# A change to a kernel

A Trainium2 kernel in raw Bass. Each change is traced through the code before it is run; then its result is given, and at the end why.

## The inputs

The reference program's inputs, by name, type and shape:

~~~text
L0_attn_x: float32 [4, 1024, 128]
L0_attn_norm_w: float32 [128]
L0_attn_in_proj_w: float32 [512, 128]
L0_attn_conv_w: float32 [256, 4]
L0_attn_conv_b: float32 [256]
L0_attn_x_proj_w: float32 [48, 256]
L0_attn_dt_proj_w: float32 [256, 16]
L0_attn_dt_proj_b: float32 [256]
L0_attn_A_log: float32 [256, 16]
L0_attn_D: float32 [256]
L0_attn_out_proj_w: float32 [128, 256]
L0_attn_norm_f_w: float32 [128]
L0_ffn_W1: float32 [8, 128, 512]
L0_ffn_b1: float32 [8, 512]
L0_ffn_W2: float32 [8, 512, 128]
L0_ffn_b2: float32 [8, 128]
L0_ffn_gate_W: float32 [128, 8]
L0_ffn_shared_W: float32 [128, 128]
L0_ffn_shared_b: float32 [128]
L0_ffn_gamma: float32 [128]
L0_ffn_beta: float32 [128]
L1_attn_Wq: float32 [16, 128, 8]
L1_attn_bq: float32 [16, 8]
L1_attn_Wk: float32 [16, 128, 8]
L1_attn_bk: float32 [16, 8]
L1_attn_Wv: float32 [16, 128, 8]
L1_attn_bv: float32 [16, 8]
L1_attn_Wo: float32 [128, 128]
L1_attn_bo: float32 [128]
L1_ffn_router_w: float32 [128, 64]
L1_ffn_w1: float32 [64, 128, 128]
L1_ffn_w2: float32 [64, 64, 128]
~~~

## The kernel

This version passes the check below. Parts that the changes do not touch are left out, as marked.

~~~python
from contextlib import ExitStack
import numpy as np
import concourse.bass as bass
from concourse import mybir
F32 = mybir.dt.float32
F32R = mybir.dt.float32r
BF16 = mybir.dt.bfloat16
I32 = mybir.dt.int32
U32 = mybir.dt.uint32
ALU = mybir.AluOpType
ACT = mybir.ActivationFunctionType
AX = mybir.AxisListType
# ... lines 13 to 41 left out
        for lo in range(0, rows.shape[0], step):
# ... lines 43 to 45 left out
def mamba_front(nc, io, keep):
    XN, U, DT, G, XT = keep["XN"], keep["U"], keep["DT"], keep["G"], keep["XT"]
    with ExitStack() as ctx:
        sb = lambda n, s, d=F32: ctx.enter_context(nc.sbuf_tensor("a_" + n, s, d))
        sem = lambda n: ctx.enter_context(nc.semaphore(n))
# ... lines 51 to 93 left out
        s_g = sem("a_bc_split")
# ... lines 95 to 106 left out
        keep["used"] += [s_w, s_zero, s_id, s_xp, *s_x, s_sq, s_ms, s_lnr, s_r, s_xn, s_xps, s_xb, s_tap, s_cv, s_u,
                         s_wp, s_wc, s_bcps, s_hi, s_g, s_dtps, s_abs, s_rel, s_e, s_l, s_t, s_t1, s_t2, s_c, s_low, s_sel, s_own]
        ctx.enter_context(nc.allow_non_contiguous_dma(reason="small per-feature vectors"))
# ... lines 110 to 220 left out
        def _(dve):
# ... lines 222 to 259 left out
            def softplus(i, k):
                dve.wait_ge(s_hi, i + 1)
                nc.vector.scalar_tensor_tensor(out=chunk(G, i), in0=chunk(G, i).bitcast(F32), scalar=low[:, 0:1],
                                               in1=ps_bc[k][:], op0=ALU.mult, op1=ALU.add).then_inc(s_g, 1)
# ... lines 264 to 278 left out
        def _(pe):
# ... lines 280 to 307 left out
            def x_proj(i, k):
                pe.wait_ge(s_u, i * 2 + 2)
                if past(i):
                    pe.wait_ge(s_g, i - 1)
# ... lines 312 to 321 left out
def mamba_scan(nc, io, keep):
# ... lines 323 to 327 left out
    with ExitStack() as ctx:
        sb = lambda n, s, d=F32: ctx.enter_context(nc.sbuf_tensor("s_" + n, s, d))
        sem = lambda n: ctx.enter_context(nc.semaphore(n))
# ... lines 331 to 367 left out
        ctx.enter_context(nc.allow_non_contiguous_dma(reason="small per-feature vectors"))
# ... lines 369 to 555 left out
def mamba_back(nc, io, keep):
    XN, U, XT, X1 = keep["XN"], keep["U"], keep["XT"], keep["X1"]
    ones, ident, eps = keep["ones"], keep["ident"], keep["eps"]
    with ExitStack() as ctx:
        sb = lambda n, s, d=F32: ctx.enter_context(nc.sbuf_tensor("k_" + n, s, d))
        def sem(n):
            keep["used_too"].append(ctx.enter_context(nc.semaphore("k_" + n)))
# ... lines 563 to 574 left out
        s_z, s_sz, s_g, s_ce, s_o, s_t, s_sq, s_m = (sem(n) for n in (
# ... lines 576 to 578 left out
        ctx.enter_context(nc.allow_non_contiguous_dma(reason="small per-feature vectors"))
# ... lines 580 to 624 left out
        def _(dve):
            nc.vector.tensor_tensor(centre[:], ident[:], ones[:], ALU.subtract).then_inc(s_ce, 1)
            with dve.Fori(0, NCH) as i:
                for c in range(2):
                    dve.wait_ge(s_sz, i * 2 + c + 1)
                    nc.vector.tensor_tensor(chunk2(U, c, i), chunk2(U, c, i), chunk2(SZ, c, i), ALU.mult).then_inc(s_g, 1)
            dve.wait_ge(s_w, 48)
            def residual(i, k):
                dve.wait_ge(s_o, i + 1)
                nc.vector.tensor_tensor(chunk(X1, i), ps_o[k][:], chunk(XT, i), ALU.add).then_inc(s_t, 1)
            def rms_norm(i, k):
                dve.wait_ge(s_r, i + 1)
                dve.wait_ge(s_sq, i + 1)
                nc.vector.scalar_tensor_tensor(out=chunk(X1, i), in0=chunk(X1, i), scalar=norm_w[:, 0:1],
                                               in1=R[:, k, :], op0=ALU.mult, op1=ALU.mult).then_inc(s_n, 1)
                dve.wait_ge(s_n, i + 1)
                nc.vector.tensor_tensor(chunk(X1, i), chunk(X1, i), chunk(XT, i), ALU.add).then_inc(s_x, 1)
            def layer_norm(i, k):
                dve.wait_ge(s_r2, i + 1)
                nc.vector.tensor_tensor(chunk(X1, i), ps_c[k][:], R2[:, k, :], ALU.mult).then_inc(s_f, 1)
            pipeline((2, rms_norm), (0, residual), (4, layer_norm))
        @block.tensor
        def _(pe):
            pe.wait_ge(s_w, 48)
            def z_proj(i, k):
                for c in range(2):
                    if past(i):
                        pe.wait_ge(s_sz, i * 2 + c - 3)
                    nc.tensor.matmul(ps_z[k][c][:], z_w[:, c * P:(c + 1) * P], chunk(XN, i), start=True, stop=True).then_inc(s_z, 1)
            twos(pe, NCH, z_proj)
            pe.wait_ge(s_ce, 1)
            def out_proj(i, k):
                pe.wait_ge(s_g, i * 2 + 2)
                if i >= 2:
                    pe.wait_ge(s_t, i - 1)
                for c in range(2):
                    mm = nc.tensor.matmul(ps_o[k][:], out_w[:, c, :], chunk2(U, c, i), start=c == 0, stop=c == 1)
                mm.then_inc(s_o, 1)
            def mean_square(i, k):
                pe.wait_ge(s_sq, i + 1)
                if i >= 2:
                    pe.wait_ge(s_ln, i - 1)
                nc.tensor.matmul(ps_m[k][:], ones[:], SQ[:, k, :], start=True, stop=True).then_inc(s_m, 1)
            def centred(i, k):
                pe.wait_ge(s_x, i + 1)
                if i >= 2:
                    pe.wait_ge(s_f, i - 1)
                nc.tensor.matmul(ps_c[k][:], centre[:], chunk(X1, i), start=True, stop=True).then_inc(s_c, 1)
            def variance(i, k):
                pe.wait_ge(s_q2, i + 1)
                if i >= 2:
                    pe.wait_ge(s_l2, i - 1)
                nc.tensor.matmul(ps_v[k][:], ones[:], SQ2[:, k, :], start=True, stop=True).then_inc(s_v, 1)
            pipeline((0, out_proj), (2, mean_square), (3, centred), (4, variance))
def mamba(nc, io, keep):
    with ExitStack() as ctx:
        sb = lambda n, s, d=F32: ctx.enter_context(nc.sbuf_tensor("m_" + n, s, d))
        own = dict(keep, used=[], back_w=(sb("z_w", [P, D_IN]), sb("out_w", [P, 2, P]), sb("norm_f_w", [P, 1])), XT=sb("XT", [P, T]), XN=sb("XN", [P, T]), U=sb("U", [P, 2, T]))
        with ExitStack() as inner:
            sb = lambda n, s, d=F32: inner.enter_context(nc.sbuf_tensor("m_" + n, s, d))
            own.update(DT=sb("DT", [P, 2, T]), G=sb("G", [P, T], F32R), selw=sb("selw", [P, 2 * NST, P // 4]))
            mamba_front(nc, io, own)
            mamba_scan(nc, io, own)
        mamba_back(nc, io, own)
NT = T // P
PER = CH // P
E0 = 8
HID = 512
HM = HID // P
BIG = 1e30
GROUPS = ((0, 8), (8, 24), (24, 32))
NGR = len(GROUPS)
GBLK = [2 * (hi - lo) + E0 - 1 for lo, hi in GROUPS]
KMAX = max(hi - lo for lo, hi in GROUPS)
QUADS = [(g, j, min(PER, GBLK[g] - j)) for g in range(NGR) for j in range(0, GBLK[g], PER)]
NQ = len(QUADS)
FIRSTB = [sum(n for _, _, n in QUADS[:q]) for q in range(NQ + 1)]
NBLK = FIRSTB[NQ]
QOF = [q for q in range(NQ) for _ in range(QUADS[q][2])]
GQ = [[q for q in range(NQ) if QUADS[q][0] == g] for g in range(NGR)]
GOF = [next(g for g, (lo, hi) in enumerate(GROUPS) if lo <= t < hi) for t in range(NT)]
RW = 6
RXS = 3
RY = 3
# ... lines 709 to 714 stand in the diff
def row_wide(ap, n):
    return ap.unsqueeze(1).broadcast_to([ap.shape[0], n, ap.shape[1]])
def turns(q, ring):
    return q // ring + 1
def projection_weights(keep):
    flat = keep["over"][:].rearrange("p t e -> p (t e)")
    return [flat[:, j * P:(j + 1) * P] for j in range(3)], flat[:, 3 * P:3 * P + 2], flat[:, 4 * P:5 * P]
def ffn(nc, io, keep):
    X1, X2, X2t, ident = keep["X1"], keep["X2"], keep["X2t"], keep["ident"]
    xs, s_xz = keep["xs"], keep["s_xz"]
    ys = [nc.dram_tensor(f"expert_rows_out{g}", [GBLK[g] * P, P], F32).ap() for g in range(NGR)]
    with ExitStack() as ctx:
        sb = lambda n, s, d=F32: ctx.enter_context(nc.sbuf_tensor("f_" + n, s, d))
        def sem(n):
            keep["used_too"].append(ctx.enter_context(nc.semaphore("f_" + n)))
            return keep["used_too"][-1]
        bank = lambda n: ctx.enter_context(nc.psum_tensor("f_" + n, [P, CH], F32))
        ACC = X2t
        X1t = sb("X1t", [P, NT, P])
        gate_w = keep["gate_w"]
        sh_w = sb("sh_w", [P, P])
        sh_b = sb("sh_b", [P, P])
        b2big = sb("b2big", [P, NT // 2, P])
        gamma = sb("gamma", [P, P])
        beta = sb("beta", [P, P])
        L = sb("L", [P, NT, E0])
        iota_i = sb("iota_i", [P, NT, E0], I32)
        iota = sb("iota", [P, NT, E0])
        oh = sb("oh", [P, 2, NT, E0])
        top = sb("top", [P, 2, NT])
        idx = sb("idx", [P, 2, NT])
        wt = sb("wt", [P, 3, NT])
        comb = sb("comb", [P, NT, E0])
        combT = sb("combT", [P, 2, P])
        trif = sb("trif", [P, P])
        tri = sb("tri", [P, P], BF16)
        onesb = sb("onesb", [P, P], BF16)
        sizes = [GROUPS[hi - 1][1] - GROUPS[lo][0] for lo, hi in PARTS_OF]
        by_part = lambda n, shape, d=F32: [sb(f"{n}{p}", shape(nt), d) for p, nt in enumerate(sizes)]
        eq = by_part("eq", lambda nt: [P, nt, E0])
        M = by_part("M", lambda nt: [P, E0 * nt], BF16)
        reset = by_part("reset", lambda nt: [P, E0, nt])
        reset_e = sb("reset_e", [P, NGR, E0])
        seen = by_part("seen", lambda nt: [P, E0, nt])
        pos = by_part("pos", lambda nt: [P, E0, nt])
        steps_i = sb("steps_i", [P, KMAX], I32)
        steps = sb("steps", [P, KMAX])
        more = sb("more", [P, NGR, E0, KMAX])
        nblk = sb("nblk", [P, NGR * E0])
        ends = sb("ends", [P, NGR * E0])
        begins = sb("begins", [P, NGR * E0])
        prod = by_part("prod", lambda nt: [P, 2, nt, E0])
        slot = by_part("slot", lambda nt: [P, 2, nt])
        idx_s = sb("idx_s", [P, 2, NT], I32)
        blk_i = sb("blk_i", [1, max(GBLK)], I32)
        blk = sb("blk", [1, max(GBLK)])
        ended = sb("ended", [1, NBLK, E0])
        eidf = sb("eidf", [1, NBLK])
        eid = sb("eid", [1, NBLK], I32)
        w1 = sb("w1", [P, RW, HID])
        w2 = sb("w2", [P, E0, HM * P])
        b1 = sb("b1", [P, RW, HM])
        XS = sb("XS", [P, RXS, PER, P])
        XT = sb("XT", [P, 2, CH])
        HT = sb("HT", [P, RH, HM, P])
        YB = sb("YB", [P, RY, PER, P])
        YG = sb("YG", [P, RG, 2, P])
        stats = sb("stats", [P, NT, 6])
        mv = sb("mv", [P, NT, 2])
        rstd = sb("rstd", [P, NT])
        ps_h = [bank(f"ps_h{m}") for m in range(RH)]
        ps_r = bank("ps_r")
        ps_y = [bank(f"ps_y{k}") for k in range(2)]
        ps_t = [bank(f"ps_t{k}") for k in range(2)]
        s_w2 = sem("w2_loaded")
        s_w, s_b2, s_z, s_k, s_lg, s_sh, s_tr = (sem(n) for n in (
            "weights", "b2_loaded", "b2_zeroed", "constants", "logits", "shared", "x_turned"))
        s_l, s_gelu, s_x1t, s_rt, s_d, s_exp, s_m, s_rk = (sem(n) for n in (
            "logits_copied", "shared_gelu", "x_token_major", "route", "difference", "gate_exp", "mask", "ranks"))
        s_ix, s_ei, s_cb, s_ct, s_ctc, s_b2m, s_a0 = (sem(n) for n in (
            "slots", "block_experts", "comb", "comb_t", "comb_t_copied", "b2_sum", "acc_begun"))
        s_sc = keep["s_dispatched"]
        s_xl = [sem(f"rows_loaded{r}") for r in range(RXS)]
        s_ew = [sem(f"expert_weights{r}") for r in range(RW)]
        s_ys = [sem(f"rows_stored{r}") for r in range(RY)]
        s_g = keep["s_gathered"]
        s_xt, s_xc, s_h, s_ht, s_y, s_yc = (sem(n) for n in (
            "rows_turned", "rows_copied", "hidden", "hidden_gelu", "expert_out", "out_copied"))
        s_add, s_ln, s_v, s_sq, s_fin, s_x2, s_x2c = (sem(n) for n in (
            "rows_added", "norm", "variance", "root", "x2_token_major", "x2_transposed", "x2_copied"))
        ctx.enter_context(nc.allow_non_contiguous_dma(reason="small per-feature vectors"))
        block = ctx.enter_context(nc.Block())
        view = lambda a: a[:].rearrange("p e t -> p t e")
        part_of = lambda k: 0 if QUADS[QOF[k]][0] < PARTS_OF[0][1] else 1
        @block.sync
        def _(sp):
            for dst, src in (
                (sh_w[:], io["sh_w"]),
                (sh_b[:], io["sh_b"].rearrange("(a n) -> a n", a=1).broadcast_to([P, P])),
                (gamma[:], io["gamma"].rearrange("(a n) -> a n", a=1).broadcast_to([P, P])),
                (beta[:], io["beta"].rearrange("(a n) -> a n", a=1).broadcast_to([P, P])),
            ):
                sp.dma_start(dst, src).then_inc(s_w, 16)
            for e in range(E0):
                sp.dma_start(w2[:, e, :].rearrange("p (m n) -> p m n", n=P), io["W2"][e].rearrange("(m p) n -> p m n", p=P)).then_inc(s_w2, 16)
            sp.wait_ge(s_z, 1)
            for t in range(NT // 2):
                sp.dma_start(b2big[t * E0:(t + 1) * E0, t, :], io["b2"]).then_inc(s_b2, 16)
            def rows_in(q):
                g, j, n = QUADS[q]
                if j == 0:
                    sp.wait_ge(s_sc[g], 16 * 2 * (GROUPS[g][1] - GROUPS[g][0]))
                if q >= RXS:
                    sp.wait_ge(s_xt, q - RXS + 1)
                sp.dma_start(XS[:, q % RXS, 0:n, :], xs[g][j * P:(j + n) * P, :].rearrange("(a p) n -> p a n", p=P)).then_inc(s_xl[q % RXS], 16)
            def weights(k):
                if k >= RW:
                    sp.wait_ge(s_y, k - RW + 1)
                r = k % RW
                if k == FIRSTB[GQ[1][0]]:
                    sp.wait_ge(s_ei, 2)
                one_e = bass.ds(sp.value_load(eid[0:1, k:k + 1], min_val=0, max_val=E0 - 1), 1)
                sp.dma_start(w1[:, r, :], io["W1"][one_e].rearrange("a p n -> p (a n)")).then_inc(s_ew[r], 16)
                sp.dma_start(b1[:, r, :], io["b1T"][one_e].rearrange("a p m -> p (a m)")).then_inc(s_ew[r], 16)
            sp.wait_ge(s_ei, 1)
            for k in range(RW):
                weights(k)
            rows_in(0)
            rows_in(1)
            for q in range(NQ):
                for k in range(max(FIRSTB[q], RW), FIRSTB[q + 1]):
                    weights(k)
                if q + 2 < NQ:
                    rows_in(q + 2)
            w, bias, v_b = projection_weights(keep)
            for dst, src in (
                [(w[j], io[n]) for j, n in enumerate(("Wq", "Wk", "Wv"))]
                + [(bias[:, j:j + 1], io[n].rearrange("h (k a) -> (h k) a", a=1)) for j, n in enumerate(("bq", "bk"))]
                + [(v_b, io["bv"].rearrange("(a h) k -> a (h k)", a=1).broadcast_to([P, P]))]
            ):
                sp.dma_start(dst, src).then_inc(keep["s_pw"], 16)
        @block.gpsimd
        def _(pool):
            nc.gpsimd.iota(iota_i[:], pattern=[[0, NT], [1, E0]], base=0, channel_multiplier=0).then_inc(s_k, 1)
            nc.gpsimd.memset(trif[:], 0.0).then_inc(s_k, 1)
            pool.wait_ge(s_k, 2)
            nc.gpsimd.affine_select(out=trif[:], in_=trif[:], compare_op=ALU.is_gt, fill=-1.0, base=0,
                                    pattern=[[1, P]], channel_multiplier=-1).then_inc(s_k, 1)
            for p in range(2):
                nc.gpsimd.memset(reset[p][:], 1.0).then_inc(s_k, 1)
            nc.gpsimd.memset(reset_e[:], 1.0).then_inc(s_k, 1)
            pool.wait_ge(s_k, 6)
            for p, (a, z) in enumerate(PARTS_OF):
                for lo, hi in GROUPS[a:z]:
                    lo -= GROUPS[a][0]
                    nc.gpsimd.memset(reset[p][:, :, lo:lo + 1], 0.0).then_inc(s_k, 1)
            nc.gpsimd.memset(reset_e[:, :, 0:1], 0.0).then_inc(s_k, 1)
            nc.gpsimd.iota(steps_i[:], pattern=[[P, KMAX]], base=0, channel_multiplier=0).then_inc(s_k, 1)
            nc.gpsimd.iota(blk_i[:], pattern=[[1, max(GBLK)]], base=0, channel_multiplier=0).then_inc(s_k, 1)
            nc.gpsimd.memset(b2big[:], 0.0).then_inc(s_z, 1)
            pool.wait_ge(s_xz, filled(keep, s_xz))
            def scatter(g):
                lo, hi = GROUPS[g]
# ... lines 878 to 883 stand in the diff
                                                oob_is_err=False).then_inc(s_sc[g], 16)
            def gather(g):
                lo, hi = GROUPS[g]
                for r in range(RY):
                    done = [q for q in range(GQ[g][-1] + 1) if q % RY == r]
                    pool.wait_ge(s_ys[r], 16 * len(done))
# ... lines 890 to 895 stand in the diff
                                                bounds_check=GBLK[g] * P - 1, oob_is_err=False).then_inc(s_g[t % RG], 16)
            scatter(0)
            scatter(1)
            gather(0)
            scatter(2)
            gather(1)
            gather(2)
        @block.scalar
        def _(act):
            nc.scalar.preload_act_table(ACT.Gelu)
            def row_major(i):
                act.wait_ge(s_tr, i + 1)
                nc.scalar.activation(X1t[:, i * PER:(i + 1) * PER, :].rearrange("p t n -> p (t n)"), ps_t[i % 2][:], ACT.Copy).then_inc(s_x1t, 1)
            for i in range(4):
                row_major(i)
            for i in range(NCH):
                act.wait_ge(s_sh, i + 1)
                nc.scalar.activation(ACC[:, i * PER:(i + 1) * PER, :].rearrange("p t n -> p (t n)"), ps_y[i % 2][:], ACT.Gelu).then_inc(s_gelu, 1)
                if i + 4 < NCH:
                    row_major(i + 4)
            nc.scalar.preload_act_table_set(LN_EXP)
            act.wait_ge(s_d, 1)
            nc.scalar.activation(wt[:, 2, :], wt[:, 0, :], ACT.Exp).then_inc(s_exp, 1)
            nc.scalar.preload_act_table(ACT.Gelu)
            def hidden(k):
                act.wait_ge(s_h, k + 1)
                act.wait_ge(s_ew[k % RW], 32 * turns(k, RW))
                if k >= RH:
                    act.wait_ge(s_y, k - RH + 1)
                for m in range(HM):
                    nc.scalar.activation(HT[:, k % RH, m, :], ps_h[k % RH][:, m * P:(m + 1) * P], ACT.Gelu,
                                         bias=b1[:, k % RW, m:m + 1]).then_inc(s_ht, 1)
            def rows_out(q):
                g, j, n = QUADS[q]
                act.wait_ge(s_yc, q + 1)
                act.dma_start(ys[g][j * P:(j + n) * P, :].rearrange("(a p) n -> p a n", p=P), YB[:, q % RY, 0:n, :]).then_inc(s_ys[q % RY], 16)
            late = 3
            def root(g, nth):
                act.wait_ge(s_v, 2 * g + nth)
                part = rstd[:, GROUPS[g][0]:GROUPS[g][1]]
                nc.scalar.activation(part, part, ACT.Sqrt).then_inc(s_sq, 1)
            for k in range(NBLK):
                hidden(k)
                for nth in (1, 2):
                    if k + 1 == FIRSTB[BESIDE + 1 + nth]:
                        root(0, nth)
                if k >= late and k - late + 1 == FIRSTB[QOF[k - late] + 1]:
                    rows_out(QOF[k - late])
            rows_out(NQ - 1)
            for g in (1, 2):
                for nth in (1, 2):
                    root(g, nth)
            for i in range(NCH):
                act.wait_ge(s_x2, i + 1)
                nc.scalar.activation(chunk(X2, i), ps_t[i % 2][:], ACT.Copy).then_inc(s_x2c, 1)
        @block.vector
        def _(dve):
            n = 0
            def link(ins):
                nonlocal n
                n += 1
                ins.then_inc(s_rt, 1)
                dve.wait_ge(s_rt, n)
            def also(ins):
                nonlocal n
                n += 1
                ins.then_inc(s_rt, 1)
            dve.wait_ge(s_k, 9 + NGR)
            also(nc.vector.tensor_copy(iota[:], iota_i[:]))
            also(nc.vector.tensor_copy(tri[:], trif[:]))
            also(nc.vector.memset(onesb[:], 1.0))
            also(nc.vector.tensor_copy(steps[:], steps_i[:]))
            also(nc.vector.tensor_copy(blk[:], blk_i[:]))
            flat = lambda a: a[:].rearrange("p e t -> p (e t)")
            def choose(p):
                lo, hi = GROUPS[PARTS_OF[p][0]][0], GROUPS[PARTS_OF[p][1] - 1][1]
                tiles = slice(lo, hi)
# ... lines 973 to 987 left out
            def place(p):
                a, z = PARTS_OF[p]
                first_tile, nt = GROUPS[a][0], sizes[p]
# ... lines 991 to 996 left out
                for g in range(a, z):
                    also(nc.vector.tensor_tensor(more[:, g], wide(seen[p][:, :, GROUPS[g][1] - first_tile - 1], KMAX), row_wide(steps[:], E0), ALU.is_gt))
                dve.wait_ge(s_rt, n)
                link(nc.vector.tensor_reduce(nblk[:, mine], more[:, a:z].rearrange("p g e k -> p (g e) k"), AX.X, ALU.add))
                link(nc.vector.tensor_tensor_scan(ends[:, mine], reset_e[:, a:z].rearrange("p g e -> p (g e)"), nblk[:, mine], 0.0, ALU.mult, ALU.add))
                link(nc.vector.tensor_tensor(begins[:, mine], ends[:, mine], nblk[:, mine], ALU.subtract))
                for g in range(a, z):
                    lo, hi = (t - first_tile for t in GROUPS[g])
                    also(nc.vector.scalar_tensor_tensor(out=pos[p][:, :, lo:hi], in0=wide(begins[:, g * E0:(g + 1) * E0], hi - lo), scalar=float(P),
                                                        in1=pos[p][:, :, lo:hi], op0=ALU.mult, op1=ALU.add))
                dve.wait_ge(s_rt, n)
                tiles = slice(first_tile, first_tile + nt)
                for r in range(2):
                    also(nc.vector.tensor_tensor(prod[p][:, r], oh[:, r, tiles, :], view(pos[p]), ALU.mult))
                dve.wait_ge(s_rt, n)
                link(nc.vector.tensor_reduce(slot[p][:].rearrange("p r t -> p (r t)"), prod[p][:].rearrange("p r t e -> p (r t) e"), AX.X, ALU.add))
                nc.vector.tensor_copy(idx_s[:, :, tiles], slot[p][:]).then_inc(s_ix, 1)
                first = begin = sum(GBLK[:a])
                for g in range(a, z):
                    also(nc.vector.tensor_tensor(ended[:, first:first + GBLK[g], :], row_wide(ends[0:1, g * E0:(g + 1) * E0], GBLK[g]),
                                                 wide(blk[:, 0:GBLK[g]], E0), ALU.is_le))
                    first += GBLK[g]
                dve.wait_ge(s_rt, n)
                link(nc.vector.tensor_reduce(eidf[:, begin:first], ended[:, begin:first, :], AX.X, ALU.add))
                nc.vector.tensor_scalar(eid[:, begin:first], eidf[:, begin:first], float(E0 - 1), None, ALU.min).then_inc(s_ei, 1)
            choose(0)
            place(0)
            dve.wait_ge(s_w, 16 * 4)
            choose(1)
            nc.vector.tensor_tensor(wt[:, 0, :], top[:, 1, :], top[:, 0, :], ALU.subtract).then_inc(s_d, 1)
            place(1)
            def shares():
                dve.wait_ge(s_exp, 1)
                link(nc.vector.tensor_scalar(wt[:, 0, :], wt[:, 2, :], 1.0, None, ALU.add))
                link(nc.vector.reciprocal(wt[:, 1, :], wt[:, 0, :]))
                link(nc.vector.tensor_tensor(wt[:, 2, :], wt[:, 2, :], wt[:, 1, :], ALU.mult))
                for r in range(2):
                    also(nc.vector.tensor_tensor(oh[:, r], oh[:, r], wide(wt[:, 1 + r, :], E0), ALU.mult))
                dve.wait_ge(s_rt, n)
                nc.vector.tensor_tensor(comb[:], oh[:, 0], oh[:, 1], ALU.add).then_inc(s_cb, 1)
            def turned_shares():
                for h in range(2):
                    dve.wait_ge(s_ct, 2)
                    nc.vector.tensor_copy(combT[:, h, :], ps_r[:, h * P:(h + 1) * P]).then_inc(s_ctc, 1)
            def biases(i):
                dve.wait_ge(s_b2m, i + 1)
                dve.wait_ge(s_gelu, i + 1)
                part = ACC[:, i * PER:(i + 1) * PER, :].rearrange("p t n -> p (t n)")
                nc.vector.scalar_tensor_tensor(out=part, in0=part, scalar=0.5, in1=ps_r[:], op0=ALU.mult, op1=ALU.add).then_inc(s_a0, 1)
            m = 0
            def rows_copy(q):
                dve.wait_ge(s_xt, q + 1)
                if q >= 2:
                    dve.wait_ge(s_h, FIRSTB[q - 1])
                cols = QUADS[q][2] * P
                nc.vector.tensor_copy(XT[:, q % 2, 0:cols], ps_t[q % 2][:, 0:cols]).then_inc(s_xc, 1)
            def out_copy(q):
                dve.wait_ge(s_y, FIRSTB[q + 1])
                if q >= RY:
                    dve.wait_ge(s_ys[q % RY], 16 * turns(q - RY, RY))
                cols = QUADS[q][2] * P
                nc.vector.tensor_copy(YB[:, q % RY].rearrange("p a n -> p (a n)")[:, 0:cols], ps_y[q % 2][:, 0:cols]).then_inc(s_yc, 1)
            def mark(ins):
                nonlocal m
                m += 1
                ins.then_inc(s_ln, 1)
                return m
            def aggregate(tiles, at):
                for t, done in zip(tiles, at):
                    dve.wait_ge(s_ln, done)
                    done = mark(nc.vector.bn_aggr(mv[:, t, :], stats[:, t, :]))
                return done
            def variance(g, done):
                part = slice(*GROUPS[g])
                dve.wait_ge(s_ln, done)
                nc.vector.tensor_scalar(rstd[:, part], mv[:, part, 1], EPS, None, ALU.add).then_inc(s_v, 1)
            def inverse(g, nth):
                part = slice(*GROUPS[g])
                dve.wait_ge(s_sq, 2 * g + nth)
                dve.wait_ge(s_ln, mark(nc.vector.reciprocal(rstd[:, part], rstd[:, part])))
            def combine(i):
                tiles = range(i * PER, (i + 1) * PER)
                g = GOF[i * PER]
                part = slice(i * PER, (i + 1) * PER)
                dve.wait_ge(s_sc[g], 16 * 2 * (GROUPS[g][1] - GROUPS[g][0]))
                mark(nc.vector.tensor_tensor(X1t[:, part, :], X1t[:, part, :], row_wide(beta[:], PER), ALU.add))
                if i == 0:
                    dve.wait_ge(s_a0, NCH)
                for r in range(2):
                    for t in tiles:
                        if r == 0:
                            dve.wait_ge(s_g[t % RG], 32 * turns(t, RG))
                        else:
                            dve.wait_ge(s_add, 2 * PER * i + t - i * PER + 1)
                        nc.vector.scalar_tensor_tensor(out=ACC[:, t, :], in0=YG[:, t % RG, r, :], scalar=wt[:, 1 + r, t:t + 1], in1=ACC[:, t, :],
                                                       op0=ALU.mult, op1=ALU.add).then_inc(s_add, 1)
                at = []
                for t in tiles:
                    dve.wait_ge(s_add, 2 * PER * i + PER + t - i * PER + 1)
                    at.append(mark(nc.vector.bn_stats(stats[:, t, :], ACC[:, t, :])))
                return aggregate(tiles, at)
            def residual(g):
                tiles = range(*GROUPS[g])
                inverse(g, 1)
                at = [mark(nc.vector.scalar_tensor_tensor(out=ACC[:, t, :], in0=ACC[:, t, :], scalar=mv[:, t, 0:1], in1=gamma[:],
                                                          op0=ALU.subtract, op1=ALU.mult)) for t in tiles]
                again = []
                for t, done in zip(tiles, at):
                    dve.wait_ge(s_ln, done)
                    again.append(mark(nc.vector.scalar_tensor_tensor(out=ACC[:, t, :], in0=ACC[:, t, :], scalar=rstd[:, t:t + 1], in1=X1t[:, t, :],
                                                                     op0=ALU.mult, op1=ALU.add)))
                at = []
                for t, done in zip(tiles, again):
                    dve.wait_ge(s_ln, done)
                    at.append(mark(nc.vector.bn_stats(stats[:, t, :], ACC[:, t, :])))
                variance(g, aggregate(tiles, at))
            def normalise(g):
                inverse(g, 2)
                for t in range(*GROUPS[g]):
                    nc.vector.tensor_scalar(ACC[:, t, :], ACC[:, t, :], mv[:, t, 0:1], rstd[:, t:t + 1],
                                            ALU.subtract, ALU.mult).then_inc(s_fin, 1)
            rows_copy(0)
            for q in range(NQ):
                if q + 1 < NQ:
                    rows_copy(q + 1)
                if q == 0:
                    shares()
                elif q == 1:
                    turned_shares()
                elif q < 2 + NCH // 2:
                    biases(2 * q - 4)
                    biases(2 * q - 3)
                if q == BESIDE:
                    combine(0)
                elif q == BESIDE + 1:
                    variance(0, combine(1))
                elif q == BESIDE + 2:
                    residual(0)
                elif q == BESIDE + 3:
                    normalise(0)
                elif q == NQ - 1:
                    variance(1, combine(5))
                elif q >= NQ - 4:
                    combine(q - NQ + 6)
                out_copy(q)
            residual(1)
            combine(6)
            normalise(1)
            variance(2, combine(7))
            residual(2)
            normalise(2)
        @block.tensor
        def _(pe):
            pe.wait_ge(keep["s_fw"], 16)
            tile = lambda t: X1[:, t * P:(t + 1) * P]
            def logits(lo, hi):
                for t in range(lo, hi):
                    out = (ps_h[0] if t >= sizes[0] else ps_r)[:, t * E0:(t + 1) * E0]
                    mm = nc.tensor.matmul(out, tile(t), gate_w[:], start=True, stop=True)
                if hi in (sizes[0], NT):
                    mm.then_inc(s_lg, 1)
            def turned(i):
                if i >= 2:
                    pe.wait_ge(s_x1t, i - 1)
                for t in range(PER):
                    mm = nc.tensor.transpose(ps_t[i % 2][:, t * P:(t + 1) * P], tile(i * PER + t), ident[:])
# ... lines 1163 to 1202 left out
            def turn(q):
                pe.wait_ge(s_xl[q % RXS], 16 * turns(q, RXS))
# ... lines 1205 to 1209 left out
            def up(k):
# ... lines 1211 to 1213 left out
                pe.wait_ge(s_ew[k % RW], 32 * turns(k, RW))
# ... lines 1215 to 1303 left out
def attn_project(nc, io, keep, dram):
    X2, Vt, Q, K = keep["X2"], keep["Vt"], keep["Q"], keep["K"]
    with ExitStack() as ctx:
        sb = lambda n, s, d=F32: ctx.enter_context(nc.sbuf_tensor("p_" + n, s, d))
        sem = lambda n: ctx.enter_context(nc.semaphore("p_" + n))
# ... lines 1309 to 1320 left out
        ctx.enter_context(nc.allow_non_contiguous_dma(reason="small per-feature vectors"))
# ... lines 1322 to 1457 left out
def attend_and_route(nc, io, keep, dram, slots):
    Vt, CX, ident, Q, K, s_ld = keep["Vt"], keep["CX"], keep["ident"], keep["Q"], keep["K"], keep["s_ld"]
    X, XM, ex, oh, w2 = keep["X2t"], keep["XM"], keep["over"], keep["oh"], keep["w2"]
    with ExitStack() as ctx:
        sb = lambda n, s, d=F32: ctx.enter_context(nc.sbuf_tensor("t_" + n, s, d))
        sem = lambda n: ctx.enter_context(nc.semaphore("t_" + n))
# ... lines 1464 to 1517 left out
        s_rt, s_if, s_nt, s_e, s_pr, s_rm, s_x, s_sc = (sem(n) for n in (
# ... lines 1519 to 1523 left out
        ctx.enter_context(nc.allow_non_contiguous_dma(reason="rows of heads"))
# ... lines 1525 to 1556 left out
        def _(pool):
# ... lines 1558 to 1594 left out
            def scatter(k):
# ... lines 1596 to 1602 left out
                pool.indirect_dma_start(out=slots, out_offset=bass.IndirectOffsetOnAxis(ap=idx_s[:, j, t:t + 1].bitcast(U32), axis=0),
                                        in_=XM[:, t, :], in_offset=None, bounds_check=SLOTS - 1, oob_is_err=False).then_inc(s_sc, 16)
# ... lines 1605 to 1634 left out
            pool.wait_ge(s_sc, 16 * TOPK * NT)
# ... lines 1636 to 2053 left out
def attention(nc, io, keep, slots):
# ... lines 2055 to 2060 left out
    with ExitStack() as ctx:
        sb = lambda n, s, d=F32: ctx.enter_context(nc.sbuf_tensor("c_" + n, s, d))
        own = dict(keep, Vt=sb("Vt", [P, NT, P]), Q=[QK[:, 2 * g] for g in range(NG)], K=[QK[:, 2 * g + 1] for g in range(NG)],
                   s_ld=[ctx.enter_context(nc.semaphore(f"heads_loaded{g}")) for g in range(NG)])
        attn_project(nc, io, own, dram)
        attend_and_route(nc, io, own, dram, slots)
def moe_experts(nc, io, keep, slots, out4, last_rows):
    ident, w1, w2, over, overT = keep["ident"], keep["w1"], keep["w2"], keep["over"], keep["overT"]
    RX = 4
    with ExitStack() as ctx:
        sb = lambda n, s, d=F32: ctx.enter_context(nc.sbuf_tensor("e_" + n, s, d))
        sem = lambda n: ctx.enter_context(nc.semaphore("e_" + n))
# ... lines 2073 to 2114 left out
        def _(pool):
            nc.gpsimd.iota(ids_i[:].rearrange("p i (e j) -> p (i e) j", j=TOPK), pattern=[[1, E1], [0, TOPK]], base=0, channel_multiplier=0).then_inc(s_id, 1)
            pool.wait_ge(keep["s_oz"], filled(keep, keep["s_oz"]))
            for i in range(NGE):
                pool.wait_ge(s_yc, i + 1)
                for e in range(GE):
                    pool.indirect_dma_start(out=out4, out_offset=bass.IndirectOffsetOnAxis(ap=dest[:, i % RX, e:e + 1].bitcast(U32), axis=0),
                                            in_=Y[:, i % RX, e, :], in_offset=None, bounds_check=T * TOPK - 1,
                                            oob_is_err=False).then_inc(s_st[i % RX], 16)
# ... lines 2124 to 2256 left out
def moe_combine(nc, io, keep, out4, last_rows, out):
    X, XM, ident, overT = keep["X2t"], keep["XM"], keep["ident"], keep["overT"]
    NP = NT // PER
    with ExitStack() as ctx:
        sb = lambda n, s, d=F32: ctx.enter_context(nc.sbuf_tensor("y_" + n, s, d))
        sem = lambda n: ctx.enter_context(nc.semaphore("y_" + n))
# ... lines 2263 to 2269 left out
        s_ld = [sem(f"rows_loaded{c}") for c in range(NP)]
        s_y, s_a, s_b, s_g, s_v, s_q, s_r, s_n, s_o = (sem(n) for n in (
            "summed", "added", "stats", "aggregated", "variance", "sqrt", "rstd", "normed", "stored"))
        block = ctx.enter_context(nc.Block())
        rows = out.rearrange("b (t p) n -> p (b t) n", p=P)
        @block.gpsimd
        def _(pool):
            nc.gpsimd.memset(last[:], 0.0).then_inc(s_z, 1)
        @block.sync
        def _(sp):
            sp.wait_ge(s_z, 1)
            for h in range(2):
                sp.dma_start(last[h * E1:(h + 1) * E1, h, :], last_rows).then_inc(s_ll, 16)
            for c in range(NP):
                tiles = out4[c * PER * P * TOPK:(c + 1) * PER * P * TOPK, :].rearrange("(t p j) n -> p t (j n)", p=P, j=TOPK)
                sp.dma_start(Y4[:, c * PER:(c + 1) * PER].rearrange("p t j n -> p t (j n)"), tiles).then_inc(s_ld[c], 16)
            for q in range(BATCH):
                sp.wait_ge(s_n, q * QTR + QTR)
                sp.dma_start(rows[:, q * QTR:(q + 1) * QTR, :], X[:, q * QTR:(q + 1) * QTR, :]).then_inc(s_o, 16)
            sp.wait_ge(s_o, 16 * BATCH)
        @block.tensor
        def _(pe):
            pe.wait_ge(s_ll, 32)
            for c in range(NP):
                if c >= 4:
                    pe.wait_ge(s_a, c - 3)
                pe.wait_ge(s_ld[c], 16)
                for j in range(TOPK):
                    nc.tensor.matmul(ps[c % 4][:].rearrange("p (t n) -> p t n", n=P), ident[:], Y4[:, c * PER:(c + 1) * PER, j, :],
                                     start=j == 0, stop=False, skip_group_check=True)
                for u in range(PER):
                    t = c * PER + u
                    mm = nc.tensor.matmul(ps[c % 4][:, u * P:(u + 1) * P], overT[:, t // 2, :], last[:, t % 2, :],
                                          start=False, stop=u == PER - 1, skip_group_check=True)
                mm.then_inc(s_y, 1)
        @block.scalar
        def _(act):
            for q in range(BATCH):
                act.wait_ge(s_v, q + 1)
                part = rstd[:, q * QTR:(q + 1) * QTR]
                nc.scalar.activation(part, part, ACT.Sqrt).then_inc(s_q, 1)
        @block.vector
        def _(dve):
            for q in range(BATCH):
                for c in (2 * q, 2 * q + 1):
                    dve.wait_ge(s_y, c + 1)
                    part = slice(c * PER, (c + 1) * PER)
                    nc.vector.tensor_tensor(X[:, part, :], ps[c % 4][:].rearrange("p (t n) -> p t n", n=P), XM[:, part, 0:P], ALU.add).then_inc(s_a, 1)
                    dve.wait_ge(s_a, c + 1)
                    for t in range(c * PER, (c + 1) * PER):
                        nc.vector.bn_stats(stats[:, t, :], X[:, t, :]).then_inc(s_b, 1)
                for t in range(q * QTR, (q + 1) * QTR):
                    dve.wait_ge(s_b, t + 1)
                    nc.vector.bn_aggr(mv[:, t, :], stats[:, t, :]).then_inc(s_g, 1)
                tiles = slice(q * QTR, (q + 1) * QTR)
                dve.wait_ge(s_g, (q + 1) * QTR)
                nc.vector.tensor_scalar(rstd[:, tiles], mv[:, tiles, 1], EPS, None, ALU.add).then_inc(s_v, 1)
                dve.wait_ge(s_q, q + 1)
                nc.vector.reciprocal(rstd[:, tiles], rstd[:, tiles]).then_inc(s_r, 1)
                dve.wait_ge(s_r, q + 1)
                for t in range(q * QTR, (q + 1) * QTR):
                    nc.vector.tensor_scalar(X[:, t, :], X[:, t, :], mv[:, t, 0:1], rstd[:, t:t + 1], ALU.subtract, ALU.mult).then_inc(s_n, 1)
def attend_and_moe(nc, io, keep, out):
    slots = keep["slots"]
    last_rows = nc.dram_tensor("last_slot_outputs", [E1, P], F32).ap()
    with ExitStack() as ctx:
        QK = ctx.enter_context(nc.sbuf_tensor("heads", [P, 2 * NG, GH, SEQ], BF16))
        flat = lambda lo, hi: QK[:, lo:hi].rearrange("p a j t -> p (a j t)").bitcast(F32)
        half = 2 * QT * P
        own = dict(keep, QK=QK, s_ew=ctx.enter_context(nc.semaphore("expert_weights")),
                   w1=flat(0, NG).rearrange("p (e n) -> p e n", n=2 * I1), w2=flat(NG, 2 * NG).rearrange("p (e n) -> p e n", n=P),
                   CX=keep["X2"][:, 0:half].rearrange("p (t n) -> p t n", n=P),
                   oh=keep["X2"][:, half:T].rearrange("p (j t e) -> p j t e", j=TOPK, e=E1))
        attention(nc, io, own, slots)
        own["overT"] = ctx.enter_context(nc.sbuf_tensor("overT", [P, NT // 2, P], F32))
        moe_experts(nc, io, own, slots, keep["out4"], last_rows)
        moe_combine(nc, io, own, keep["out4"], last_rows, out)
def build(nc, io, out):
    with ExitStack() as ctx:
        sb = lambda n, s, d=F32: ctx.enter_context(nc.sbuf_tensor(n, s, d))
        keep = dict(ones=sb("mean_ones", [P, P]), eps=sb("eps", [P, 1]), one=sb("one", [P, 1]), ident=sb("ident", [P, P]))
        keep["s_dispatched"] = [ctx.enter_context(nc.semaphore(f"dispatched{g}")) for g in range(NGR)]
        keep["s_gathered"] = [ctx.enter_context(nc.semaphore(f"gathered{r}")) for r in range(RG)]
        keep["out4"] = nc.dram_tensor("token_expert_rows", [T * TOPK, P], F32).ap()
        keep["s_oz"] = ctx.enter_context(nc.semaphore("token_rows_zeroed"))
        keep["X1"] = sb("X1", [P, NT * ROW])
        keep["used_too"] = []
        keep["xs"] = [nc.dram_tensor(f"expert_rows{g}", [GBLK[g] * P, P], F32).ap() for g in range(NGR)]
        keep["s_xz"] = ctx.enter_context(nc.semaphore("expert_rows_zeroed"))
        keep["slots"] = nc.dram_tensor("slots", [SLOTS, ROW], F32).ap()
        keep["s_zb"] = ctx.enter_context(nc.semaphore("slots_zeroed"))
        keep["s_fw"] = ctx.enter_context(nc.semaphore("gate_weights"))
        keep["gate_w"] = ctx.enter_context(nc.sbuf_tensor("gate_w", [P, E0], F32))
        keep["s_kw"] = ctx.enter_context(nc.semaphore("back_weights"))
        mamba(nc, io, keep)
        keep["X2"] = sb("X2", [P, T])
        keep["X2t"] = sb("X2t", [P, NT, P])
        keep["over"] = sb("over", [P, NT, E1])
        keep["s_pw"] = ctx.enter_context(nc.semaphore("projection_weights"))
        ffn(nc, io, keep)
        keep["XM"] = keep["X1"][:].rearrange("p (t n) -> p t n", n=ROW)
        attend_and_moe(nc, io, keep, out)
def kernel(**inputs):
    import concourse.bacc as _bacc
    from concourse.bass_utils import run_bass_kernel_spmd as _run
    mixer = lambda n: inputs["L0_attn_" + n]
    gated = lambda n: inputs["L0_ffn_" + n]
    laid = dict(
        xT=mixer("x").reshape(T, P).T, norm_w=mixer("norm_w"), in_wT=mixer("in_proj_w").T,
        conv_w=mixer("conv_w"), conv_b=mixer("conv_b"), xp_w=mixer("x_proj_w"), xp_wT=mixer("x_proj_w").T, dt_wT=mixer("dt_proj_w").T,
        dt_b=mixer("dt_proj_b"), A_log=mixer("A_log"), D=mixer("D"), out_wT=mixer("out_proj_w").T, norm_f_w=mixer("norm_f_w"),
        gate_w=gated("gate_W"), sh_w=gated("shared_W"), sh_b=gated("shared_b"), gamma=gated("gamma"), beta=gated("beta"),
        b2=gated("b2"), W1=gated("W1"), W2=gated("W2"), b1T=gated("b1").reshape(E0, HM, P).transpose(0, 2, 1),
        router_w=inputs["L1_ffn_router_w"], w1=inputs["L1_ffn_w1"], w2=inputs["L1_ffn_w2"],
        **{n: inputs["L1_attn_" + n].transpose(1, 0, 2).reshape(P, P) for n in ("Wq", "Wk", "Wv")},
        **{n: inputs["L1_attn_" + n] for n in ("Wo", "bq", "bk", "bv", "bo")},
    )
    nc = _bacc.Bacc("TRN2", target_bir_lowering=False, num_devices=1)
    arrays, io = {}, {}
    for name, a in laid.items():
        a = np.ascontiguousarray(a)
        arrays[f"in_{name}_dram"] = a
        io[name] = nc.dram_tensor(f"in_{name}_dram", a.shape, mybir.dt.from_np(a.dtype), kind="ExternalInput").ap()
    out = nc.dram_tensor("out_0_dram", (BATCH, SEQ, P), F32, kind="ExternalOutput").ap()
    build(nc, io, out)
    r = _run(nc, [arrays], core_ids=[0])
    return r.results[0]["out_0_dram"]
~~~

## The check

Each version is built for the chip and then run in the instruction-level simulator with its race detector on. The run must end, and the outputs must be finite and agree with the reference within bounds. A version can fail by a data race, a semaphore race, a deadlock, NaN or inf, wrong values, a read of memory that it has not written, or a refusal by the build. The simulator fills memory that was never written with NaN and refuses most reads of bytes that still belong to an earlier tile. The race detector takes semaphore waits and drains, with what follows from them, as order. Queue order serves between TensorE's matmuls and transposes, except in the row-tile case below; on another engine it does not order a compute instruction's write after an earlier compute instruction's read, whatever the distance. It also counts as data races, when nothing orders them, two engines on one PSUM bank and 32-partition quadrant, reads included; two matmuls from different row tiles of one tiling mode into one bank and quadrant; and two Pool instructions in which different Q7 cores both read or both write the same 16 partitions, the cores being counted from each operand's start partition. A wait on an engine's compute instruction covers its earlier compute instructions. Most reads of SBUF or PSUM bytes last written under another tensor's name are refused, padding included.

## Change 1, to the kernel above

~~~diff
--- before.py
+++ after.py
@@ -709,6 +709,7 @@
 RH = 3
 PARTS_OF = ((0, 1), (1, NGR))
 RG = 16
+FLIGHT = 2
 BESIDE = GQ[1][4]
 def wide(ap, n):
     return ap.unsqueeze(2).broadcast_to([ap.shape[0], ap.shape[1], n])
@@ -878,6 +879,8 @@
                 pool.wait_ge(s_x1t, -(-hi // PER))
                 pool.wait_ge(s_ix, 1 if g < PARTS_OF[0][1] else 2)
                 for t in range(lo, hi):
+                    if t - lo >= FLIGHT:
+                        pool.wait_ge(s_sc[g], 32 * (t - lo - FLIGHT + 1))
                     for r in range(2):
                         pool.indirect_dma_start(out=xs[g], out_offset=bass.IndirectOffsetOnAxis(ap=idx_s[:, r, t:t + 1].bitcast(U32), axis=0),
                                                 in_=X1t[:, t, :], in_offset=None, bounds_check=GBLK[g] * P - 1,
@@ -890,6 +893,8 @@
                 for t in range(lo, hi):
                     if t >= RG:
                         pool.wait_ge(s_add, 2 * PER * ((t - RG) // PER + 1))
+                    if t - lo >= FLIGHT:
+                        pool.wait_ge(s_g[(t - FLIGHT) % RG], 32 * turns(t - FLIGHT, RG))
                     for r in range(2):
                         pool.indirect_dma_start(out=YG[:, t % RG, r, :], out_offset=None, in_=ys[g],
                                                 in_offset=bass.IndirectOffsetOnAxis(ap=idx_s[:, r, t:t + 1].bitcast(U32), axis=0),
~~~

### Trace

1. The diff, hunk by hunk.
 - Constants: adds `FLIGHT = 2` beside `RG = 16`. It is a plain integer that sizes no buffer.
 - `scatter(g)` on the Pool queue: before tile t, from the third tile of the group on, adds `pool.wait_ge(s_sc[g], 32 * (t - lo - FLIGHT + 1))`. The semaphore touched is `s_sc[g]`, and the DMAs throttled write `xs[g]` from `X1t`.
 - `gather(g)` on the Pool queue: adds `pool.wait_ge(s_g[(t - FLIGHT) % RG], 32 * turns(t - FLIGHT, RG))`. The semaphores touched are the ring `s_g[0..15]`, and the DMAs write `YG[:, t % RG, r, :]`.

2. Names. `FLIGHT` is global, `turns` is defined at module level as `q // ring + 1`, and `RG` was already used in `s_g[t % RG]`. No operand, shape or tensor is new, so no space or operand rule is touched.

3. Scatter by hand, g=0, lo=0, hi=8. Each tile issues two indirect DMAs, each with `.then_inc(s_sc[g], 16)`, so 32 per tile.
 - t=0 and t=1 issue with no new wait: four DMAs, 64 possible increments.
 - t=2 waits for 32*(2-0-2+1) = 32.
 - t=3 waits for 64, with 96 issued.
 - t=7 waits for 192, with tiles 0 to 6 issued, 224 possible.
 The group ends at 256, which equals the 16*2*8 in `rows_in` and `combine`.

4. Can the scatter wait hang? At t=2 the increments demanded come from four DMAs already issued ahead of it in Pool program order; at t=7 likewise, 192 of 224. For g=1, lo=8: t=10 waits for 32 with 64 issued, and t=23 waits for 448 with 480 issued. Those DMAs depend on nothing behind the wait, so no cycle forms.

5. Which increments meet the wait for 32 at t=2? The intended ones are the two DMAs of tile 0. Those of tile 1 are on the same semaphore and already in flight, since nothing stands between t=1's issue and t=0's completion. The Trainium skill's DMA page says that each of 16 engines posts its +1 independently, and that two DMAs in flight on one semaphore let a later one's early engine completions fill a wait meant for the first; it asks for one semaphore per in-flight slot. Here 32 of 64 unordered increments suffice, so the wait can be met by a mix of tiles 0 and 1.

6. Does queue order on Pool rescue it? The same page says that two DMAs on one engine's queue are not ordered in their writes, and nothing orders DMAs across the 16 engines. A strongly ordered increment fixes order within one engine only, so a fast engine can count tile 1 before a slow one counts tile 0. The ambiguity stays, and repeats at t=3 to t=7 and in groups 1 and 2.

7. Does the early pass damage data? `X1t` is only read by the scatters, and `combine` rewrites it after the full total 16*2*(hi-lo). `rows_in` reads `xs[g]` after the same total. The new wait guards no bytes, so values and data order are unaffected; what remains is the wait itself.

8. Gather by hand, g=0. t=2 waits for `s_g[0]` at 32*turns(0,16) = 32. Only tile 0's two DMAs have incremented `s_g[0]`, so 32 is its full count at that point. A middle trip, g=1, t=18: first `s_add` >= 2*4*((18-16)//4+1) = 8, then `s_g[0]` at 32*turns(16) = 64; tiles 0 and 16 issued exactly 64. Last, t=31: `s_g[29 % 16]` = `s_g[13]` at 32*turns(29) = 64, from tiles 13 and 29.

9. Can tile 16's increments cloud tile 0's wait? Tile 16 issues after the wait on `s_g[0]` at 32 in Pool program order, and after `s_add`. The ring keeps one tile per semaphore in flight, so the gather half is unambiguous. In each group the waited tile is at least lo, already issued, so there is no hang.

10. Weighing. The gather wait names a semaphore whose every issued increment it demands, while the scatter wait demands a partial count of a semaphore shared by several open DMAs. It arises at the first trip with t - lo = 2 in `scatter(0)`, whatever the schedule, because the issue order is fixed. No earlier fault in data, space or progress was found. The forecast is a semaphore race on `s_sc[0]`; the remaining doubt is whether the detector credits same-queue DMAs with order.

Verdict before the run: it fails with a semaphore race (chance of passing: 17 in 100).

### Result

The version failed with a semaphore race.

~~~text
SemaphoreRace: Pool (I-6107) waits for semaphore $100 dispatched0 >= 32, which can be met by Pool (I-6095) (incremented it to 16), Pool (I-6098) (incremented it to 32) and also by Pool (I-6101) (incremented it to 48), Pool (I-6104) (incremented it to 64): on hardware the wait may pass after either.
~~~

## Trying a fix

Step 5 found this fault: Pool I-6107 is the t=2 wait for 32 on `dispatched0`; I-6095 and I-6098 are tile 0, I-6101 and I-6104 tile 1. A repair must demand every increment issued so far; pausing after each `FLIGHT` tiles does so and keeps `s_sc[g]` totals.

~~~diff
--- before.py
+++ after.py
@@ -880,6 +880,6 @@
                 pool.wait_ge(s_ix, 1 if g < PARTS_OF[0][1] else 2)
                 for t in range(lo, hi):
-                    if t - lo >= FLIGHT:
-                        pool.wait_ge(s_sc[g], 32 * (t - lo - FLIGHT + 1))
+                    if t > lo and (t - lo) % FLIGHT == 0:
+                        pool.wait_ge(s_sc[g], 32 * (t - lo))
                     for r in range(2):
                         pool.indirect_dma_start(out=xs[g], out_offset=bass.IndirectOffsetOnAxis(ap=idx_s[:, r, t:t + 1].bitcast(U32), axis=0),
~~~

At t=2 exactly 64 is issued and 64 demanded; at each later pause the two also agree, up to 448 at t=22 of group 1. Later increments are ordered after the wait, and at most two tiles of a group's scatter are open. No count changes and no wait depends on later work. Step 8 holds for the gather ring. The remaining risk is a second race on the `s_g` waits hidden by the first, which seems small. Chance of passing: 92 in 100.

The patched version passed the check.

The run confirms that the patched scatter waits pass and that no second race was hidden behind them; it was not run on a chip. The patch cures the fault with more order than the change asked for. It is not the only repair, as "must" in the try suggests: a semaphore for each open tile, as the gather has in `s_g`, would also do and would keep the sliding window. Tile 1 has to land before tile 2 is issued, so a pair no longer overlaps the next one, as a sliding window would allow. The limit of two open tiles stays, and the gather hunk is untouched.

## Why change 1 failed

The deciding rule is in the Trainium skill's DMA page: DMAs in flight need not complete in issue order, and a partial count on a semaphore they share does not say which has landed. In the printed lines the earlier kernel waited on `s_sc[g]` only for the full total, 256 in group 0, which needs every increment.

On a chip the wait could pass early, but it guards no bytes: the readers and `combine` wait for full totals, and without it the scatters ran unthrottled. Only the throttle would loosen (not run).

The trace in hindsight. Step 5 decided it, and steps 6 and 10 carried it to the verdict. Recounting steps 3, 4 and 8 holds: t=7 asks 192 of 224, t=10 asks 32 of 64, t=23 asks 448 of 480, and the gather asks 32 at t=2 and 64 at t=18 and t=31. The result settles the doubt left in step 10 for this wait: the detector does not take the increments of these four DMAs from the Pool queue as ordered. The patched version leaves the gather waits unchanged and passes, which agrees with steps 8 and 9. Step 7's view that no data is damaged rests on the full-total waits in `rows_in` and `combine`, both printed.

To carry over. When a change adds a throttle that waits for part of the count of a semaphore shared by several open DMAs, sum all increments already issued on it at that wait. If the wait needs fewer, the DMAs that it does not count can meet it, unless they are ordered after the completion of those that it counts. Where they are not, either wait for the whole issued count, or give each in-flight slot its own semaphore.
